# A change to a kernel

A Trainium2 kernel in Tile. Each change is traced through the code before it is run; then its result is given, and at the end why.

## The inputs

From the reference program:

~~~python
kernel_name = 'mk_conv_attn_hybrid_d2_conv_nchw96_99bd79'
~~~

The reference program's inputs, by name, type and shape:

~~~text
x: float32 [32, 96, 56, 56]
L0_conv_w1: float32 [576, 96]
L0_conv_g1: float32 [576]
L0_conv_b1: float32 [576]
L0_conv_m1: float32 [576]
L0_conv_v1: float32 [576]
L0_conv_wdw: float32 [576, 1, 3, 3]
L0_conv_gdw: float32 [576]
L0_conv_bdw: float32 [576]
L0_conv_mdw: float32 [576]
L0_conv_vdw: float32 [576]
L0_conv_w2: float32 [96, 576]
L0_conv_g2: float32 [96]
L0_conv_b2: float32 [96]
L0_conv_m2: float32 [96]
L0_conv_v2: float32 [96]
L1_attn_w1: float32 [192, 96]
L1_attn_bn1_gamma: float32 [192]
L1_attn_bn1_beta: float32 [192]
L1_attn_bn1_mean: float32 [192]
L1_attn_bn1_var: float32 [192]
L1_attn_r: float32 [192, 192]
L1_attn_i: float32 [192, 192]
L1_attn_rb: float32 [192]
L1_attn_ib: float32 [192]
L1_attn_w2: float32 [96, 192]
L1_attn_bn2_gamma: float32 [96]
L1_attn_bn2_beta: float32 [96]
L1_attn_bn2_mean: float32 [96]
L1_attn_bn2_var: float32 [96]
L1_ffn_W1: float32 [384, 96]
L1_ffn_b1: float32 [384]
L1_ffn_W2: float32 [96, 384]
L1_ffn_b2: float32 [96]
~~~

## The kernel

This version passes the check below. Parts that the changes do not touch are left out, as marked.

~~~python
import heapq
from contextlib import ExitStack
import numpy as np
import concourse.bass as bass
import concourse.tile as tile
from concourse import mybir
from concourse.masks import make_identity
from concourse._compat import with_exitstack
F32 = mybir.dt.float32
F16 = mybir.dt.float16
BF16 = mybir.dt.bfloat16
F8 = mybir.dt.float8e5
AF = mybir.ActivationFunctionType
ALU = mybir.AluOpType
PSUM = bass.MemoryType.PSUM
DRAM = bass.MemoryType.DRAM
C = 96
HD = 576
S = 56
NT = S * S
HA = 192
HF = 384
SK = 2 * S
PK = 64 + S
NP = S // 2
R = 28
XR = R + 1
W = R * S
XW = XR * S
NK = 4
G = 7
RP = R // 2
EPS = 1e-5
KD = SK + 2
TAPS = [(0, 0)] + [(a, b) for a in (-1, 0, 1) for b in (-1, 0, 1) if (a, b) != (0, 0)]
def dft_constants():
    t = 2 * np.pi / NT
    n = np.arange(S)
    g = np.arange(NP)
    sign = (-1.0) ** n
    a1 = np.zeros((S, 2, NP))
    a1[:, 0] = np.cos(t * S * np.outer(n, g))
    a1[:, 1] = -np.sin(t * S * np.outer(n, g))
    a1[:, 1, 0] = sign
    wb = np.zeros((2, S, NP, 2, S))
    for k1 in range(1, NP):
        p = t * np.outer(n, k1 + S * n)
        wb[0, :, k1, 0], wb[1, :, k1, 0] = np.cos(p), np.sin(p)
        wb[0, :, k1, 1], wb[1, :, k1, 1] = -np.sin(p), np.cos(p)
    p0 = t * S * np.outer(n, g)
    p28 = t * np.outer(n, NP + S * g)
    wb[0, :, 0, 0, :NP] = np.cos(p0)
    wb[0, :, 0, 1, :NP] = -np.sin(p0)
    wb[0, :, 0, 1, 0] = sign
    wb[1, :, 0, 0, NP:] = np.cos(p28)
    wb[1, :, 0, 1, NP:] = -np.sin(p28)
    wb /= S
    wb = wb.reshape(2, NP, 2, NP, 2, S).transpose(0, 2, 1, 3, 4, 5)
    q = t * S * np.outer(n, n)
    wc = np.zeros((2, S, 2, S))
    wc[0, :, 0], wc[1, :, 0] = np.cos(q), -np.sin(q)
    wc[0, :, 1], wc[1, :, 1] = np.sin(q), np.cos(q)
    ws = np.zeros((2, S, 2, S))
    ws[0, :NP, 0], ws[1, :NP, 0] = np.cos(p0).T, -np.sin(p0).T
    ws[1, 0, 0] = sign
    ws[0, NP:, 1], ws[1, NP:, 1] = np.cos(p28).T, -np.sin(p28).T
    wd = np.zeros((2, 2, NP, NP, 2, S))
    for pair in range(NP):
        for b in range(2):
            p = t * (S * np.outer(g, n) + (2 * pair + b) * g[:, None])
            wd[b, 0, :, pair, b] = np.cos(p)
            wd[b, 1, :, pair, b] = -np.sin(p)
            wd[b, 1, 0, pair, b] = sign
    wd = np.concatenate([wd.reshape(SK, NP, SK) / S, np.zeros((2, NP, SK))], 0)
    wd[SK] = 1.0
    token = np.arange(NT)
    ref = S * (token % S) + token // S
    phi = (NT * (ref == 0) - 1.0 - (-1.0) ** ref) / 2 / S
    wd[SK + 1] = phi.reshape(NP, SK)
    return {
        "wa": a1.reshape(S, SK // 2).astype(np.float32),
        "wb": wb.reshape(SK, NP * SK).astype(np.float32),
        "wc": wc.reshape(SK, SK).astype(np.float32),
        "ws": ws.reshape(SK, SK).astype(np.float32),
        "wd": wd.reshape(KD, NP * SK).astype(np.float32),
    }
START = {"last": 9, "front": 7, "mid": 62, "back": 98}
PACE = {"last": 3.023, "front": 0.4, "mid": 0.54, "back": 0.45}
CHAIN = 0.6
SPARSE = 0.75
FILLER = 0.23
OFF = (-4.5, 0.5, 0.5, 8.5)
AT = (3.0, 0.5)
DOUBLE = (1, 3)
TAIL = 3
class Step:
    def __init__(self, engine, cost, emit, after, take, give, late, rank, at):
        self.engine, self.cost, self.emit = engine, cost, emit
        self.take, self.give, self.late = take, give, late
        self.rank, self.at = rank, at
        self.left = len(after)
        self.next = []
        for a in after:
            a.next.append(self)
class Plan:
    LATE = {"PE": 0.23, "ACT": 0.18, "DVE": 0.15}
    WINDOW = 3.413
    LITTLE, FULL = 0.58, 0.965
    def __init__(self, free):
        self.free = dict(free)
        self.steps = []
        self.now = self.pace = 0.0
        self.window, self.share, self.slow = 0, {}, False
        self.moving = []
        self.filler, self.recent = None, []
    def stretched(self, now, work):
        at = now
        while work > 1e-9:
            w = int(at / self.WINDOW + 1e-9)
            while self.window < w:
                x = self.share.pop(self.window, 0.0) / self.WINDOW
                if x < self.LITTLE:
                    self.slow = True
                elif x >= self.FULL:
                    self.slow = False
                self.window += 1
            rate = 0.5 if self.slow else 1.0
            use = min(work / rate, max((w + 1) * self.WINDOW - at, 1e-6))
            self.share[w] = self.share.get(w, 0.0) + use
            at += use
            work -= use * rate
        return at - now
    def sparse(self, now):
        self.recent = [r for r in self.recent if r[1] > now - self.WINDOW]
        return sum(b - max(a, now - self.WINDOW) for a, b in self.recent) < SPARSE * self.WINDOW
    def moved(self, now, moves):
        size, rate, extra = moves
        start = now + 1.4
        end = start + size / rate
        self.moving = [m for m in self.moving if m[1] > start - 20]
        wait = sum(max(0.0, min(end, b) - max(start, a)) for a, b in self.moving)
        self.moving.append((start, start + 1.3 * size / rate))
        return end + wait + extra - now
    def job(self, now, pace):
        self.now, self.pace = now, pace
    def step(self, engine, cost, emit, after=(), take=(), give=(), late=None, rank=None):
        late = self.LATE.get(engine, 0.1) if late is None else late
        if rank is None:
            rank = self.now
            self.now += self.pace
        s = Step(engine, cost, emit, list(after), list(take), list(give), late, rank, len(self.steps))
        self.steps.append(s)
        return s
    def emit(self):
        ready = {s.engine: [] for s in self.steps}
        idle = dict.fromkeys(ready, True)
        for s in self.steps:
            if not s.left:
                heapq.heappush(ready[s.engine], (s.rank, s.at, s))
        events, count, left = [(0.0, 0, None, None)], 1, len(self.steps)
        work = sum(s.engine == "PE" for s in self.steps)
        while events:
            now = events[0][0]
            while events and events[0][0] <= now:
                _, _, engine, s = heapq.heappop(events)
                if engine:
                    idle[engine] = True
                elif s:
                    for b in s.give:
                        self.free[b] += 1
                    for n in s.next:
                        n.left -= 1
                        if not n.left:
                            heapq.heappush(ready[n.engine], (n.rank, n.at, n))
            for engine, heap in ready.items():
                if not idle[engine]:
                    continue
                passed, wanted = [], set()
                while heap:
                    item = heapq.heappop(heap)
                    s = item[2]
                    short = {b for b in s.take if self.free[b] < s.take.count(b)}
                    if short or wanted.intersection(s.take):
                        wanted |= short
                        passed.append(item)
                        continue
                    for b in s.take:
                        self.free[b] -= 1
                    s.emit()
                    left -= 1
                    idle[engine] = False
                    cost = self.stretched(now, s.cost) if engine == "PE" else s.cost
                    if engine == "PE":
                        self.recent.append((now, now + cost))
                        work -= 1
                    late = self.moved(now, s.late) if isinstance(s.late, tuple) else s.late
                    heapq.heappush(events, (now + cost, count, engine, None))
                    heapq.heappush(events, (now + cost + late, count + 1, None, s))
                    count += 2
                    break
                for item in passed:
                    heapq.heappush(heap, item)
                if engine == "PE" and idle[engine] and work and now > 0 and self.sparse(now):
                    self.filler()
                    idle[engine] = False
                    cost = self.stretched(now, FILLER)
                    self.recent.append((now, now + cost))
                    heapq.heappush(events, (now + cost, count, engine, None))
                    count += 1
        assert not left, "a step waits for a buffer that nothing frees"
@with_exitstack
def tile_kernel(ctx: ExitStack, tc: tile.TileContext, d: dict, out: bass.AP):
    nc = tc.nc
    nimg = d["x"].shape[0]
    x = d["x"].rearrange("i c a b -> i c (a b)")
    const = ctx.enter_context(tc.tile_pool(name="const", bufs=1))
    psa = ctx.enter_context(tc.tile_pool(name="psa", bufs=3, space=PSUM))
    psw = ctx.enter_context(tc.tile_pool(name="psw", bufs=1, space=PSUM))
    dram = ctx.enter_context(tc.tile_pool(name="scratch", bufs=2, space=DRAM))
    pw = psw.tile([128, 2, 512], F32, name="pw", tag="pw")
    def psum():
        return psa.tile([128, 2, 512], F32, name="ps", tag="ps")
    def slots(ps):
        return ps.rearrange("p j (q w) -> p (j q) w", w=128)
    def cst(shape, name, dt=F32):
        return const.tile(shape, dt, name=name, tag=name)
    def newton(o, s, v, tmp):
        nc.vector.reciprocal(o, s)
        nc.vector.tensor_mul(tmp, o, o)
        nc.vector.scalar_tensor_tensor(tmp, tmp, -0.5, v, ALU.mult, ALU.mult)
        nc.vector.scalar_tensor_tensor(o, tmp, 1.5, o, ALU.add, ALU.mult)
    w2 = ctx.enter_context(tc.tile_pool(name="w2", bufs=2))
    w1 = ctx.enter_context(tc.tile_pool(name="w1", bufs=1))
    ident = cst([128, 128], "ident")
    ident16 = cst([C, C], "ident16", F16)
    ident8 = cst([SK, SK], "ident8", F8)
    w1T = cst([C, HD], "w1T")
    w2T = cst([128, NK + 1, C], "w2T")
    wdw = cst([128, NK + 1, 9], "wdw")
    watt = cst([C + 1, HA], "watt")
    w2a = cst([128, 2, C], "w2a")
    cw = cst([128, 2, 4], "cw")
    wa = cst([PK, 64], "wa")
    wc = cst([SK, SK], "wc")
    ws = cst([SK, SK], "ws")
    b1 = cst([128, NK + 1], "b1")
# ... lines 247 to 259 left out
    scratch = [w1.tile([128, G * SK], F32, name="eo", bufs=3) for _ in range(3)]
    scratch += [w2.tile([128, G * SK], F32, name="V") for _ in range(2)]
    scratch.append(w1.tile([SK, 2 * G * SK], F32, name="wb"))
    scratch += [w2.tile([SK, G * HA], F32, name="yb") for _ in range(2)]
    used = [0] * len(scratch)
    def tmp(p, n, dt=F32):
        words = n if dt == F32 else n // 2
        t = next(j for j, v in reversed([*enumerate(scratch)]) if v.shape[0] >= p and used[j] + words <= v.shape[1])
        v = scratch[t][0:p, used[t] : used[t] + words]
        used[t] += words
        return v if dt == F32 else v.bitcast(dt)
    def load(queue, o, src):
        queue.dma_start(out=o, in_=src)
        return o
    def row(queue, name, n, p):
        return load(queue, tmp(p, n), d[name].partition_broadcast(p))
    def column(queue, at):
        with nc.allow_non_contiguous_dma(reason="96 numbers"):
            return load(queue, tmp(1, C), d["cols"][:, at : at + 1].rearrange("c o -> o c"))
# ... lines 279 to 282 left out
    make_identity(nc, ident)
    nc.gpsimd.memset(wa[:, S:], 0.0)
    nc.gpsimd.memset(xnT[0:C, :, S:64], 0.0)
    nc.gpsimd.memset(xnT[C : C + 1, :, :], 1.0)
    nc.gpsimd.memset(band, 0.0)
    nc.gpsimd.memset(hl[0][0:64, 0, :], 0.0)
    nc.gpsimd.memset(hl[1][64:128, RP, :], 0.0)
    nc.gpsimd.memset(ones, 1.0)
    def loads():
        q = nc.sync
# ... lines 293 to 322 left out
    def fetch():
        given.append(next(loads))
    def scale_of(g, v, p, n):
        s, r, w = tmp(p, n), tmp(p, n), tmp(p, n)
        nc.vector.tensor_scalar_add(v, v, EPS)
        nc.scalar.activation(r, v, AF.Sqrt)
        newton(s, r, v, w)
        nc.vector.tensor_mul(s, s, g)
        return s
    def shift_of(o, b, m, s, w):
        nc.vector.tensor_mul(w, m, s)
        nc.vector.tensor_sub(o, b, w)
# ... lines 335 to 337 left out
        j, at = divmod(128 * k, 512)
# ... lines 339 to 351 left out
    def bands(j):
        def f():
            for dc in range(3):
                for i in range(2):
                    for o in range(2):
                        dr = 2 * j - 1 + i - o
                        if abs(dr) <= 1:
                            at, to = slice(64 * i, 64 * i + 64), slice(64 * o, 64 * o + 64)
                            k = 3 * (dr + 1) + dc
                            nc.vector.tensor_scalar_mul(band[at, j, dc, to], ident[at, at], wdw[at, NK, k : k + 1])
        return f
    def second():
        g, v, b, m = given[0]
        s = scale_of(g, v, 128, C)
        sh, rest = tmp(1, C), tmp(1, C)
        shift_of(sh, b, m, s[0:1, :], rest)
        for n in range(3):
            part = tmp(1, 4 * C, BF16)
            nc.vector.tensor_copy(part.rearrange("p (q c) -> p q c", q=4), sh.unsqueeze(1).to_broadcast([1, 4, C]))
            nc.scalar.dma_start(out=shb[n : n + 1, :, :].rearrange("p q c -> p (q c)"), in_=part)
            nc.vector.tensor_sub(rest, sh, part[:, 0:C])
            sh = rest
        nc.vector.tensor_mul(w2T, w2T, s.unsqueeze(1).to_broadcast([128, NK + 1, C]))
    def attention():
        g, v, b, m = given[1]
        s1 = scale_of(g, v, C + 1, HA)
        nc.vector.tensor_mul(watt[0:C, :], watt[0:C, :], s1[0:C, :])
        mean = tmp(C, C)
        nc.vector.memset(mean, 1.0 / C)
        ps = psum()
        nc.tensor.matmul(ps[0:C, 0, 0:HA], lhsT=mean, rhs=watt[0:C, :], start=True, stop=True)
        nc.vector.tensor_sub(watt[0:C, :], watt[0:C, :], ps[0:C, 0, 0:HA])
        sh1 = tmp(C + 1, HA)
        shift_of(sh1, b, m, s1, v)
        nc.vector.tensor_copy(watt[C : C + 1, :], sh1[C : C + 1, :])
# ... lines 387 to 408 left out
    def ffn():
        f1, f2, fb, fc = given[3]
        nc.vector.tensor_copy(ident16, ident[0:C, 0:C])
        nc.vector.tensor_copy(ident8, ident[0:SK, 0:SK], saturate=False)
        nc.vector.tensor_copy(w1q, f1, saturate=False)
        nc.vector.tensor_copy(w2q, f2, saturate=False)
        for o, v, p, n in ((b1q, fb, 128, 3), (b2q, fc, C, 1)):
            v8 = tmp(p, 8, F8)[:, 0:n]
            nc.vector.tensor_copy(v8, v, saturate=False)
            nc.vector.tensor_copy(o, v8)
    xs, acc, ydr, gdr, tdr = {}, {}, {}, {}, {}
    base = [0, R - 1]
    QW = XW // 4
    HALVES = ((0, 4), (4, G))
# ... lines 423 to 430 left out
    step = plan.step
    def pe(n, m, passes):
        return passes * max(0.855 * n, 0.88 * m) / 1000
    def act(n, columns=0, source=0.05):
        return source + 0.835 * n / 1000 + 0.093 * columns
    def dve(n, fixed=0.13):
        return fixed + n / 960
    def read(n):
        return n * 4, 170e3, 1.5
    def written(n):
        return n * 4, 170e3, 3.0
    bands_set = [step("DVE", 1.2, bands(j), rank=2.0 + j) for j in range(2)]
    sets = []
    for n, (f, count) in enumerate(((second, 7), (attention, 6), (mixer, 21), (ffn, 4))):
        t = step("SP", 0.55 * count, fetch, sets[-1:], late=(150e3, 170e3, 1.5), rank=-20.0 + n)
        sets.append(step("DVE", 3.0, f, sets[-1:] + [t], rank=14.0 + 4 * n))
    second_set, mixer_set, *mid_set = sets
    def spare(name, p, n):
        t = w1.tile([128, R, S], F32, name=name, bufs={"acc": 7, "product": 3}[name])
        return t.rearrange("p r c -> p (r c)")[0:p, 0:n]
    loaded, ready, strips, taken = {}, {}, {}, {}
    def load_half(img, s):
        n = 2 * img + s
        def load():
            xs[img, s] = xs_ring[n % 3]
            at = base[s] * S
            nc.sync.dma_start(out=xs[img, s][0:C, :], in_=x[img, :, at : at + XW])
        after = []
        if n >= 3:
            i, t = divmod(n - 3, 2)
            after = [taken[i, t], strips[i, t, "hl"]]
        loaded[img, s] = step("SP", 0.1, load, after, late=read(C * XW), rank=16 * n - 24)
    def unit(img, s, k):
        n = (2 * img + s) * NK + k
# ... lines 465 to 467 left out
        def weight(dr, dc):
            at = 3 * (dr + 1) + dc + 1
            return wdw[:, k, at : at + 1]
        def expand(h):
            def mm():
                if h == 0:
                    u["hs"] = w2.tile([128, XR, S], F32, name="hs", bufs=3)
# ... lines 475 to 484 left out
            def evict():
                flat = u["hs"].rearrange("p r c -> p (r c)")
                nc.scalar.activation(
                    flat[:, 2 * h * QW : 2 * (h + 1) * QW].rearrange("p (j w) -> p j w", j=2),
                    u[h][:, :, 0:QW],
                    AF.Relu,
                    bias=b1[:, k : k + 1],
                )
            after = [loaded[img, s]] if h == 0 else [u["first"]]
            e = u["first"] = step("PE", pe(QW, 128, 4), mm, after, ["ps"] + ["hs"] * (h == 0), rank=4 * n + OFF[0] + h)
            return step("ACT", act(2 * QW, 1), evict, [e], [], ["ps"], rank=4 * n + OFF[0] + h)
        e = [expand(0), expand(1)]
        def begin():
            acc[img, s, k] = w1.tile([128, R, S], F32, name="acc", bufs=7)
            nc.scalar.activation(
                acc[img, s, k],
                u["hs"][:, o + up : o + up + R, :],
                AF.Identity,
                scale=weight(up, 0),
                bias=bd[:, k : k + 1],
            )
        def span(dr, dc):
            return max(0, -(o + dr)), min(R, XR - o - dr), max(0, -dc), S - max(0, dc)
        def product(dr):
            def f():
                ra, rb, _, _ = span(dr, 0)
                u["p", dr] = w1.tile([128, R, S], F32, name="product", bufs=3)
                nc.scalar.activation(
                    u["p", dr][:, ra:rb, :], u["hs"][:, ra + o + dr : rb + o + dr, :], AF.Copy, scale=weight(dr, 0)
                )
            return f
        def tap(dr, dc):
            def f():
                ra, rb, ca, cb = span(dr, dc)
                src = u["hs"][:, ra + o + dr : rb + o + dr, ca + dc : cb + dc]
                dst = acc[img, s, k][:, ra:rb, ca:cb]
                nc.vector.scalar_tensor_tensor(dst, src, weight(dr, dc), dst, ALU.mult, ALU.add)
            return f
        def add(to, dr):
            def f():
                ra, rb, _, _ = span(dr, 0)
                t = acc[img, s, k] if to is None else u["p", to]
                nc.gpsimd.dma_start(
                    out=t[:, ra:rb, :].rearrange("p r c -> p (r c)"),
                    in_=u["p", dr][:, ra:rb, :].rearrange("p r c -> p (r c)"),
                    accum_op=ALU.add,
                )
            return f
        def finish():
            nc.scalar.activation(acc[img, s, k], acc[img, s, k], AF.Relu)
        t = step("ACT", act(W, 2, 0.09), begin, e, ["acc"], rank=4 * n + OFF[1])
        c = [step("ACT", act(W, 1, 0.09), product(0), e, ["product"], rank=4 * n + AT[0])]
        rest = [q for q in TAPS[1:] if q != (up, 0)]
        if k in DOUBLE:
            rest.remove((-up, 0))
            c.append(step("ACT", act(W, 1, 0.09), product(-up), e, ["product"], rank=4 * n + AT[1]))
        for at, q in enumerate(rest):
            last = q == rest[-1]
            t = step("DVE", dve(W - 28, 0.16), tap(*q), [t] + c * last, [], ["hs"] * last, rank=4 * n + OFF[2] + at * 3.5 / len(rest))
        if k in DOUBLE:
            c = [step("POOL", 1.0, add(0, -up), c, [], ["product"], late=(W * 128 * 4, 200e3, 0.0), rank=4 * n + AT[1])]
        t = step("POOL", 1.0, add(None, 0), [t] + c, [], ["product"], late=(W * 128 * 4, 200e3, 0.0), rank=4 * n + 3)
        ready[img, s, k] = step("ACT", act(W, 0, 0.09), finish, [t], rank=4 * n + OFF[3])
    def last_channels(img, s):
        plan.job(32 * img + 16 * s + START["last"], PACE["last"])
        u = {}
        H = hl[s]
        row = R * s - base[s]
        whole = slice(1 - s, RP + 1 - s)
        def expand():
            xv = xs[img, s].rearrange("p (r c) -> p r c", c=S)
            u["e"] = psum()
            def mm(i, j, at, n):
                a = row + at
                nc.tensor.matmul(
                    u["e"][64 * i : 64 * i + 64, j, (0 if n == 7 else 392) : (392 if n == 7 else 448)],
                    lhsT=w1T[:, NK * 128 :],
                    rhs=xv[0:C, a : a + 2 * n - 1 : 2, :],
                    start=True,
                    stop=True,
                )
            for j in range(2):
                for i in range(2):
                    mm(i, j, 2 * (whole.start + 7 * j) - 1 + i, 7)
            if s == 0:
                mm(1, 0, 0, 1)
            else:
                mm(0, 1, 2 * RP - 1, 1)
        def evict():
            bias = b1[:, NK : NK + 1]
            nc.scalar.activation(
                H[:, whole, :].rearrange("p (j r) c -> p j (r c)", j=2), u["e"][:, :, 0:392], AF.Relu, bias=bias
            )
            at = slice(64 - 64 * s, 128 - 64 * s)
            nc.scalar.activation(
                H[at, RP * s, :], u["e"][at, s, 392:448], AF.Relu, bias=bias[at, :]
            )
        e = step("PE", pe(392, 128, 4) + 0.12, expand, [loaded[img, s]], ["ps", f"hl{s}"])
        strips[img, s, "hl"] = e
        a = step("ACT", act(784, 1) + act(S, 1), evict, [e], [], ["ps"])
        def tap(o, j, t, dc, rows=slice(None), **k):
            pv = u["d"][64 * t : 64 * t + 64, o, 0 : 7 * S].rearrange("p (r c) -> p r c", c=S)
            ca, cb = max(0, -dc), S - max(0, dc)
            q = 7 * t + j
            nc.tensor.matmul(
                pv[:, :, ca:cb],
                lhsT=band[rows, j, dc + 1, 64 * o : 64 * o + 64],
                rhs=H[rows, q : q + 7, ca + dc : cb + dc],
                skip_group_check=True,
                **k,
            )
        def strip(o):
            def f():
                if o == 0:
                    acc[img, s, NK] = w1.tile([128, RP, S], F32, name="al", bufs=2)
                    u["d"] = psum()
                for dc in (0, -1, 1):
                    for t in range(2):
                        tap(o, o, t, dc, start=(dc == 0), stop=False)
            return f
        def edges():
            for dc in (0, -1, 1):
                for t in range(2):
                    for o in range(2):
                        tap(o, 1 - o, t, dc, slice(64 * o, 64 * o + 64), start=False, stop=(dc == 1))
        def finish():
            nc.scalar.activation(
                acc[img, s, NK].rearrange("p (r o) c -> p o r c", o=2),
                u["d"][:, :, 0 : 7 * S].rearrange("p o (r c) -> p o r c", c=S),
                AF.Relu,
                bias=bd[:, NK : NK + 1],
            )
        t = step("PE", pe(7 * S, 128, 6), strip(0), [a] + bands_set, ["ps", "al"])
        t = step("PE", pe(7 * S, 128, 6), strip(1), [t])
        t = [step("PE", pe(7 * S, 128, 6), edges, [t], [], [f"hl{s}"])]
        strips[img, s] = step("ACT", act(14 * S, 1), finish, t, [], ["ps"])
    def chain(t, steps, **tokens):
        for n, f in enumerate(steps):
            take = tokens.get("take", []) if n == 0 else []
            give = tokens.get("give", []) if n == len(steps) - 1 else []
            t = [step("DVE", 0.08, f, t, take, give, rank=plan.now)]
            plan.now += CHAIN * plan.pace
        return t
    def norm(u, tag, n, p, after, shift, take, give):
        stt = nc.vector.scalar_tensor_tensor
        def sums():
            if "spare" in u:
                at = G * C
                u["st"] = u["spare"][:, at : at + 6 * n].rearrange("p (q v) -> p q v", v=6)
                at += 6 * n
                u["w"], u["sd"], u["d"], u["r"], *m = (u["spare"][:, at + n * v : at + n * v + n] for v in range(5))
            else:
                u["st"] = w2.tile([p, n, 6], F32, name=f"st{tag}")
                u["w"], u["sd"], u["d"], u["r"], *m = (
                    w2.tile([p, n], F32, name=f"{v}{tag}") for v in ("w", "sd", "d", "r") + ("m",) * shift
                )
            u["m"] = m[0] if shift else None
            for q in range(G):
                nc.vector.bn_stats(u["st"][:, q, :], u["t"][:, q, :])
        def more():
            for q in range(G, n):
                nc.vector.bn_stats(u["st"][:, q, :], u["t"][:, q, :])
        def both(name, at, op):
            return lambda: nc.vector.tensor_tensor(u[name], u["st"][:, :, at], u["st"][:, :, at + 3], op)
        def root():
            nc.scalar.activation(u["sd"], u["w"], AF.Sqrt, scale=1.0 / C)
        t = [step("DVE", 1.12, sums, after, take)]
        if n > G:
            t.append(step("DVE", 1.12, more, t))
        first = [both("d", 1, ALU.subtract), both("w", 2, ALU.add)] + [both("m", 1, ALU.add)] * shift
        t = chain(t, first[:1]) + [s for f in first[1:] for s in chain(t, [f])]
        t = chain(
            t,
            [
                lambda: stt(u["d"], u["d"], C / 4.0, u["d"], ALU.mult, ALU.mult),
                lambda: stt(u["w"], u["d"], C * EPS, u["w"], ALU.add, ALU.add),
            ],
        )
        t = [step("ACT", 0.1, root, t)]
        last = [
            lambda: nc.vector.reciprocal(u["r"], u["sd"]),
            lambda: nc.vector.tensor_mul(u["d"], u["r"], u["r"]),
            lambda: stt(u["d"], u["d"], -0.5 / C, u["w"], ALU.mult, ALU.mult),
            lambda: stt(u["r"], u["d"], 1.5, u["r"], ALU.add, ALU.mult),
        ]
        if shift:
            last.append(lambda: stt(u["m"], u["m"], -0.5, u["r"], ALU.mult, ALU.mult))
        return chain(t, last, give=give)
    sent, turns = {}, {}
    def front(img, s):
        plan.job(32 * img + 16 * (s + 1) + START["front"], PACE["front"])
        u = {}
        x0 = (R * s - base[s]) * S
        def conv(i):
            def f():
                if i == 0:
                    if s == 0:
                        ydr[img] = dram.tile([2, NP, S, HA], F32, name="ydr", bufs=4)
                        tdr[img] = dram.tile([2, SK, RP * C], F32, name="tdr", bufs=4)
                    u["t"] = w1.tile([SK, RP, C], F32, name="xt")
                def add(n, t, src, rhs, rows=slice(None), **k):
                    nc.tensor.matmul(
                        u["pw"][0:SK, t, n % 4, 0:C],
                        lhsT=src[rows, (G * t + n) * SK : (G * t + n + 1) * SK],
                        rhs=rhs,
                        skip_group_check=True,
                        **k,
                    )
                if i % 4 == 0:
                    u["pw"] = pw[:, :, 0 : 4 * C].rearrange("p t (q c) -> p t q c", c=C)
                    n = min(4, G - i)
                    for t in range(2):
                        for m in range(i, i + n):
                            src = xs[img, s][:, x0 : x0 + W]
                            add(m, t, src, ident[0:C, 0:C], start=(m == i), stop=False, is_transpose=True)
                        nc.tensor.matmul(
                            u["pw"][0:SK, t, 0:n, 0:C],
                            lhsT=ones,
                            rhs=shb[:, 0:n, :],
                            start=False,
                            stop=False,
                            skip_group_check=True,
                        )
                for t in range(2):
                    for k in range(NK):
                        src = acc[img, s, k].rearrange("p r c -> p (r c)")
                        add(i, t, src, w2T[:, k, :], start=False, stop=False)
                if i in (3, 6):
                    last = acc[img, s, NK].rearrange("p r c -> p (r c)")
                    for n in range(i - i % 4, i + 1):
                        for t in range(2):
                            rows = slice(64 * t, 64 * t + 64)
                            nc.tensor.matmul(
                                u["pw"][0:SK, t, n % 4, 0:C],
                                lhsT=last[rows, n * SK : (n + 1) * SK],
                                rhs=w2T[rows, NK, :],
                                start=False,
                                stop=True,
                                skip_group_check=True,
                            )
            return f
        def evict(a, b):
            def f():
                nc.scalar.activation(
                    u["t"].rearrange("p (t i) c -> p t i c", t=2)[:, :, a:b, :],
                    u["pw"][0:SK, :, 0 : b - a, 0:C],
                    AF.Copy,
                )
            return f
        def keep():
            nc.sync.dma_start(out=tdr[img][s], in_=u["t"].rearrange("p q c -> p (q c)"))
        t = [ready[img, s, k] for k in range(NK)] + [strips[img, s], second_set]
        ev = []
        for i in range(G):
            n = min(4, G - i) if i % 4 == 0 else 0
            cost = pe(C, SK, 16) + n * (pe(C, SK, 2) + 0.13)
            if i in (3, 6):
                cost += pe(C, SK, 2 * (i % 4 + 1))
            t = [
                step(
                    "PE",
                    cost,
                    conv(i),
                    t,
                    ["pw"] * (i % 4 == 0) + ["xt"] * (i == 0) + ["ydr", "tdr"] * (s == 0 and i == 0),
                    (["acc"] * 4 + ["al"]) * (i == G - 1),
                )
            ]
            if i in (3, 6):
                a = i - i % 4
                ev.append(step("ACT", act((i + 1 - a) * 2 * C), evict(a, i + 1), t, [], ["pw"]))
        taken[img, s] = t[0]
        sent[img, s] = step("SP", 0.1, keep, ev, late=written(2 * SK * G * C))
        t = norm(u, "a", RP, SK, ev, False, ["norma"], [])
        for j in range(2):
            mixer_in(img, s, j, u, t)
    def mixer_in(img, s, j, v, after):
        h = 2 * s + j
        u = {}
        def scale():
            at = slice(G * j, G * j + G)
            u["xn"] = w1.tile([SK, G, C], F32, name="xn", tag="brief", bufs=3)
            nc.vector.tensor_mul(u["xn"], v["t"][:, at, :], v["r"][:, at].unsqueeze(2).to_broadcast([SK, G, C]))
        t = step("DVE", dve(G * C, 0.06), scale, after + [sent[img, s]] * j + [mixer_set], ["brief"], ["norma", "xt"] * j)
        def turn():
            u["ps"] = psum()
            pv = slots(u["ps"])
            for q in range(G):
                nc.tensor.transpose(pv[0:C, q, 0:SK], u["xn"][:, q, :], ident[0:SK, 0:SK])
        def turned():
            nc.scalar.activation(
                xnT[0:C, :, :].rearrange("p q (b w) -> p q b w", b=2)[:, :, :, 0:S],
                slots(u["ps"])[0:C, 0:G, 0:SK].rearrange("p q (b w) -> p q b w", b=2),
                AF.Copy,
            )
        t = step("PE", pe(SK, C, G), turn, [t], ["ps", "xnT"], ["brief"])
        t = step("ACT", act(G * SK), turned, [t], [], ["ps"])
        def project(i, a, b):
            def f():
                u["p", i] = psum()
                u["z", i] = w2.tile([PK, 4, HA], F32, name="z")
                pv = u["p", i].rearrange("p j (q w) -> p (j q) w", w=256)
                for q in range(a, b):
                    nc.tensor.matmul(
                        pv[0:PK, q - a, 0:HA],
                        lhsT=xnT[:, q, 0:PK],
                        rhs=watt,
                        start=True,
                        stop=True,
                    )
            return f
        def bend(i, a, b):
            def f():
                pv = u["p", i].rearrange("p j (q w) -> p (j q) w", w=256)
                nc.scalar.activation(u["z", i][:, 0 : b - a, :], pv[0:PK, 0 : b - a, 0:HA], AF.Relu)
            return f
        def spread():
            u["ya"] = w1.tile([PK, 2, 4, HA], F32, name="ya")
            for b in range(2):
                u["y", b] = psum()
            for j in range(2):
                for b in range(2):
                    at = slice(64 * b, 64 * b + S)
                    for c in range(2):
                        z = u["z", c]
                        rhs = z[at, 2 * j - c : 2 * j - c + 2, :] if c == 0 or j else z[at, 0:1, :].to_broadcast([S, 2, HA])
                        n = 64 - 8 * c
                        nc.tensor.matmul(
                            u["y", b][64 * c : 64 * c + n, j, 0 : 2 * HA], lhsT=wa[at, 0:n], rhs=rhs, start=True, stop=True
                        )
        def gather(b):
            def f():
                nc.scalar.activation(
                    u["ya"][:, b, :, :].rearrange("p (j q) h -> p j (q h)", j=2),
                    u["y", b][0:PK, :, 0 : 2 * HA],
                    AF.Copy,
                )
            return f
        ends = []
        for i, (a, b) in enumerate(HALVES):
            n = b - a
            p = step("PE", pe(HA, SK, 2 * n), project(i, a, b), [t], ["ps", "z"], ["xnT"] * i)
            ends.append(step("ACT", act(n * HA), bend(i, a, b), [p], [], ["ps"]))
        p = step("PE", pe(2 * HA, 64, 4), spread, ends, ["ps", "ps", "ya"], ["z", "z"])
        ends = [step("ACT", act(4 * HA), gather(b), [p], [], ["ps"]) for b in range(2)]
        def send():
            yv = ydr[img].rearrange("ri g (b p) h -> b (ri g) (p h)", b=2)
            for b in range(2):
                for c in range(2):
                    at = (h * G + 4 * c) * HA
                    nc.sync.dma_start(
                        out=yv[b, :, at : at + (4 - c) * HA],
                        in_=u["ya"][64 * c : 64 * c + S, b, c:4, :].rearrange("p q h -> p (q h)"),
                    )
        sent[img, "y", h] = step("SP", 0.3, send, ends, [], ["ya"], late=written(SK * G * HA))
    def mid(img, half):
        g0 = 2 * G * half
        last = img == nimg - 1 and half == 1
        plan.job(32 * img + START["mid"] + 16 * half, PACE["mid"])
        u = {}
        def matrix():
            if last:
                u["wb"] = spare("acc", SK, 2 * G * SK).rearrange("p (k m) -> p k m", m=SK)
            else:
                u["wb"] = w1.tile([SK, 2 * G, SK], F32, name="wb")
            nc.sync.dma_start(
                out=u["wb"].rearrange("p k m -> p (k m)"), in_=d["wb"][:, g0 * SK : (g0 + 2 * G) * SK]
            )
        def load(t):
            def f():
                if last:
                    u["yb", t] = spare("acc", SK, G * HA).rearrange("p (g h) -> p g h", h=HA)
                else:
                    u["yb", t] = w2.tile([SK, G, HA], F32, name="yb")
                for ri in range(2):
                    nc.sync.dma_start(
                        out=u["yb", t][S * ri : S * (ri + 1), :, :],
                        in_=ydr[img][ri, g0 + G * t : g0 + G * (t + 1)].rearrange("g p h -> p g h"),
                    )
            return f
        after = [sent[img, "y", h] for h in range(4)] + mid_set
        WB, YB = ("acc", "acc") if last else ("wb", "yb")
        w = step("SP", 0.1, matrix, after[:1], [WB], late=read(2 * G * SK * SK))
        yb = [
            step("SP", 0.1, load(t), after, [YB], ["ydr"] * (half and t), late=read(SK * G * HA))
            for t in range(2)
        ]
        def spread(part):
            def f():
                u["V", part] = w2.tile([128, G, 2, S], F32, name="V")
                u["eo", part] = w1.tile([128, G, 2, S], F32, name="eo", bufs=3)
                u["X", part] = psum()
                pv = slots(u["X", part])
                for q in range(G):
                    for s in range(2) if part == 2 else (part,):
                        if part == 2:
                            o, lhsT = pv[64 * s : 64 * s + 64, q, 0:SK], u["yb", s][:, q, 128:HA]
                        else:
                            o, lhsT = pv[:, q, 0:SK], u["yb", s][:, q, 0:128]
                        nc.tensor.matmul(o, lhsT=lhsT, rhs=u["wb"][:, G * s + q, :], start=True, stop=True)
            return f
        real = half == 0
        def weigh(part):
            def f():
                j = part // 2
                rd, im, rb, ib = (cw[:, j, n : n + 1] for n in range(4))
                V = u["V", part]
                Xv = slots(u["X", part])[:, 0:G, 0:SK].rearrange("p q (r w) -> p q r w", r=2)
                nc.scalar.activation(V[:, :, 0, :], Xv[:, :, 1, :], AF.Identity, scale=im, bias=rb)
                nc.scalar.activation(V[:, :, 1, :], Xv[:, :, 0, :], AF.Identity, scale=im, bias=ib)
                if real and part != 1:
                    u["real", part] = w1.tile([128, 2], F32, name=f"real{j}")
                    nc.scalar.activation(u["real", part], Xv[:, 0, :, 0], AF.Relu, scale=rd, bias=rb)
            return f
        def combine(part, op):
            def f():
                rd = cw[:, part // 2, 0:1]
                X = slots(u["X", part])[:, 0:G, 0:SK]
                V = u["V", part].rearrange("p q r w -> p q (r w)")
                to = V
                if op == ALU.subtract:
                    to = u["b", part] = w1.tile([128, G, SK], F32, name="sb", tag="brief", bufs=3)
                nc.vector.scalar_tensor_tensor(to, X, rd, V, ALU.mult, op)
            return f
        def bend(part):
            def f():
                nc.scalar.activation(u["V", part], u["V", part], AF.Relu)
            return f
        def fold(part):
            def f():
                j = part // 2
                a, e = u["V", part], u["eo", part]
                b = u["b", part].rearrange("p q (r w) -> p q r w", r=2)
                nc.vector.scalar_tensor_tensor(
                    e[:, :, 0, :], b[:, :, 0, :], m2rb[:, j : j + 1], a[:, :, 0, :], ALU.max, ALU.add
                )
                nc.vector.scalar_tensor_tensor(
                    e[:, :, 1, :], b[:, :, 1, :], 0.0, a[:, :, 1, :], ALU.min, ALU.add
                )
            return f
        def place(part):
            def f():
                n = 64 if part == 2 else 128
                nc.vector.tensor_copy(u["eo", part][0:n, 0, :, 0], u["real", part][0:n, :])
            return f
        folds = []
        for part in (0, 2, 1):
# ... lines 932 to 934 left out
            t = step(
                "PE",
                cost,
                spread(part),
# ... lines 939 to 942 left out
            t = step("ACT", 2 * act(392, 2) + 0.24 * r, weigh(part), [t])
            t = step("DVE", dve(784), combine(part, ALU.subtract), [t])
            t = step("DVE", dve(784), combine(part, ALU.add), [t], [], ["ps"])
            t = step("ACT", act(784, 0, 0.09), bend(part), [t])
            t = step("DVE", 2 * dve(392, 0.1), fold(part), [t], [], ["V", "brief"])
            folds.append(step("DVE", 0.08, place(part), [t]) if r else t)
        def half_project():
            for t in range(2):
# ... lines 951 to 961 left out
        def project(t):
            def f():
                for q in range(G):
                    nc.tensor.matmul(
                        slots(u["P", t])[0:SK, q, 0:C],
                        lhsT=u["eo", t][:, q, :, :].rearrange("p r w -> p (r w)"),
                        rhs=w2a[:, 0, :],
                        start=False,
                        stop=True,
                        skip_group_check=True,
                    )
            return f
        def projected(t):
            def f():
                u["p", t] = w1.tile([SK, G * C], F32, name="pj", tag="brief", bufs=3)
                nc.scalar.activation(
                    u["p", t].rearrange("p (q c) -> p q c", c=C), slots(u["P", t])[0:SK, 0:G, 0:C], AF.Copy
                )
            return f
        n = G * C // 2
        def invert(t):
            def f():
                p = u["p", t]
                ps = u["I", t] = psum()
                if half == 0 and t == 0:
                    nc.tensor.matmul(ps[0:SK, 0, 0:C], lhsT=ws, rhs=p[:, 0:C], start=True, stop=True)
                    nc.tensor.matmul(ps[0:SK, 0, C:n], lhsT=wc, rhs=p[:, C:n], start=True, stop=True)
                else:
                    nc.tensor.matmul(ps[0:SK, 0, 0:n], lhsT=wc, rhs=p[:, 0:n], start=True, stop=True)
                nc.tensor.matmul(ps[0:SK, 1, 0:n], lhsT=wc, rhs=p[:, n:], start=True, stop=True)
            return f
        def inverted(t):
            def f():
                if (img, "g") not in sent:
                    gdr[img] = dram.tile([NP, SK, C], F32, name="gdr", bufs=3)
                    sent[img, "g"] = True
                u["g", t] = w1.tile([SK, G * C], F32, name="gc", tag="brief", bufs=3)
                nc.scalar.activation(
                    u["g", t].rearrange("p (j w) -> p j w", j=2), u["I", t][0:SK, :, 0:n], AF.Copy
                )
            return f
        def send(t):
            def f():
                gv = gdr[img].rearrange("p (b ri g) c -> ri (p b) (g c)", b=2, ri=2)
                at = (g0 + G * t) * C
                for ri in range(2):
                    nc.sync.dma_start(out=gv[ri, :, at : at + G * C], in_=u["g", t][S * ri : S * (ri + 1), :])
            return f
        turns.setdefault(img, [])
        t0 = step("PE", pe(C, SK, 2 * G) + 0.1, half_project, folds, ["ps", "ps"], ["eo"])
        for t in range(2):
            p = step("PE", pe(C, SK, 2 * G), project(t), [t0], ["brief"], ["eo"])
            p = step("ACT", act(G * C), projected(t), [p], [], ["ps"])
            take = ["ps", "brief"] + ["gdr"] * (half == 0 and t == 0)
            p = step("PE", pe(n, SK, 4), invert(t), [p] + turns[img], take, ["brief"])
            turns[img] = [p]
            p = step("ACT", act(G * C), inverted(t), [p], [], ["ps"])
            sent[img, "g", half, t] = step("SP", 0.2, send(t), [p], [], ["brief"], late=written(SK * G * C))
    def back(img, h):
        plan.job(32 * img + START["back"] + 8 * h, PACE["back"])
        u = {}
        n = G * SK // 2
        tail = img >= nimg - TAIL
        last = img == nimg - 1 and h >= 2
        TT, NF = ("product", []) if last else ("tt", ["normf"])
        def matrix():
            u["wd"] = w1.tile([KD, G * SK], F32, name="wd")
            nc.sync.dma_start(out=u["wd"], in_=d["wd"][:, G * SK * h : G * SK * (h + 1)])
        def load():
            nc.sync.dma_start(
                out=gd[0:SK, :, :], in_=gdr[img][G * h : G * (h + 1)].rearrange("q p c -> p q c")
            )
        def residual():
            if last:
                u["spare"] = spare("product", SK, R * S)
                u["t"] = u["spare"][:, 0 : G * C].rearrange("p (q c) -> p q c", c=C)
            else:
                u["t"] = w2.tile([SK, G, C], F32, name="tt")
            nc.sync.dma_start(out=u["t"].rearrange("p q c -> p (q c)"), in_=tdr[img][h // 2, :, G * C * (h % 2) : G * C * (h % 2 + 1)])
        after = [sent[img, "g", half, t] for half in range(2) for t in range(2)]
        loads = [
            step("SP", 0.1, matrix, after[:1], ["wd"], late=read(KD * G * SK)),
            step("SP", 0.1, load, after, ["gd"], ["gdr"] * (h == 3), late=read(SK * G * C)),
        ]
        res = step(
            "SP", 0.1, residual, after[:1] + [sent[img, h // 2]], [TT], ["tdr"] * (h == 3), late=read(SK * G * C)
        )
        def spread():
            u["ps"] = psum()
            pv = slots(u["ps"])
            for q in range(G):
                nc.tensor.matmul(
                    pv[0:SK, q, 0:C], lhsT=u["wd"][:, SK * q : SK * (q + 1)], rhs=gd[:, q, :], start=True, stop=True
                )
        def add():
            nc.vector.tensor_add(u["t"], u["t"], slots(u["ps"])[0:SK, 0:G, 0:C])
        t = step("PE", pe(C, SK, 2 * G), spread, loads + [res], ["ps"], ["wd", "gd"])
        t = step("DVE", dve(G * C, 0.06), add, [t], [], ["ps"])
        t = norm(u, "f", G, SK, [t], True, NF, [])
        def quantize(a, b):
            def f():
                if a == 0:
                    u["u8"] = w1.tile([SK, G, C], F8, name="u8")
                for q in range(a, b):
                    o, t, r, m = u["u8"][:, q, :], u["t"][:, q, :], u["r"][:, q : q + 1], u["m"][:, q : q + 1]
                    if tail:
                        nc.vector.tensor_scalar(o, t, r, m, ALU.mult, ALU.add, saturate=False)
                    else:
                        nc.scalar.activation(o, t, AF.Identity, scale=r, bias=m, saturate=False)
            return f
        engine, cost = ("DVE", 0.16) if tail else ("ACT", 0.36)
        t = step(engine, 4 * cost, quantize(0, 4), t, ["u8"])
        t = step(engine, 3 * cost, quantize(4, G), [t], [], NF)
        def turn():
            u["ps"] = psum()
            pv = slots(u["ps"])
            for q in range(G):
                nc.tensor.matmul(pv[0:C, q, 0:SK], lhsT=u["u8"][:, q, :], rhs=ident8, start=True, stop=True)
        def turned():
            u["uT"] = w1.tile([C, G * SK], F8, name="uT")
            nc.scalar.activation(
                u["uT"].rearrange("p (q w) -> p q w", w=SK),
                slots(u["ps"])[0:C, 0:G, 0:SK],
                AF.Copy,
                saturate=False,
            )
        t = step("PE", 0.4, turn, [t], ["ps", "uT"], ["u8"])
        t = step("ACT", act(G * SK), turned, [t], [], ["ps"])
        def inner(c):
            def f():
                if c == 0:
                    u["h8"] = w1.tile([128, 3, G * SK], F8, name="h8")
                u["h", c] = w2.tile([128, G * SK], F16, name="h16")
# ... lines 1095 to 1104 left out
        def copied(c):
            def f():
                nc.scalar.activation(u["h", c].rearrange("p (j w) -> p j w", j=2), u["H", c][:, :, 0:n], AF.Copy)
            return f
        def bend(c):
            def f():
                nc.vector.tensor_scalar(u["h", c], u["h", c], b1q[:, c : c + 1], 0.0, ALU.add, ALU.max)
            return f
        def quantized(c):
            def f():
                if tail:
                    nc.vector.tensor_copy(u["h8"][:, c, :], u["h", c], saturate=False)
                else:
                    nc.scalar.activation(u["h8"][:, c, :], u["h", c], AF.Copy, saturate=False)
            return f
        ends = []
        for c in range(3):
            p = step("PE", 0.38, inner(c), [t], ["ps", "h16"] + ["h8"] * (c == 0), ["uT"] * (c == 2))
            t = p
            p = step("ACT", act(784), copied(c), [p], [], ["ps"])
            p = step("DVE", 0.34, bend(c), [p])
            engine, cost = ("DVE", 0.34) if tail else ("ACT", act(784, 0, 0.09))
            ends.append(step(engine, cost, quantized(c), [p], [], ["h16"]))
        def outer():
            u["y"] = w1.tile([C, G * SK], F16, name="y16")
            u["ps"] = psum()
            for j in range(2):
                for c in range(3):
                    nc.tensor.matmul(
                        u["ps"][0:C, j, 0:n],
                        lhsT=w2q[:, c, :],
                        rhs=u["h8"][:, c, n * j : n * (j + 1)],
                        start=(c == 0),
                        stop=(c == 2),
                    )
        def rounded():
            nc.scalar.activation(u["y"].rearrange("p (j w) -> p j w", j=2), u["ps"][0:C, :, 0:n], AF.Copy)
        def shift():
            nc.vector.tensor_scalar_add(u["y"], u["y"], b2q)
        def total():
            u["o"] = w1.tile([C, G, SK], F32, name="o", tag="brief", bufs=3)
# ... lines 1146 to 1162 left out
        def copied_out():
            nc.scalar.activation(u["o"], slots(u["ps"])[0:C, 0:G, 0:SK], AF.Copy)
        def store():
            nc.sync.dma_start(
                out=out[img, :, G * SK * h : G * SK * (h + 1)], in_=u["o"].rearrange("p q w -> p (q w)")
            )
        t = step("PE", 1.0, outer, ends, ["ps", "y16"], ["h8"])
        t = step("ACT", act(784), rounded, [t], [], ["ps"])
        t = step("DVE", 0.34, shift, [t])
        t = step("PE", 1.08, total, [t], ["ps", "brief"], [TT, "y16"])
        t = step("ACT", 0.97, copied_out, [t], [], ["ps"])
        step("SP", 0.1, store, [t], [], ["brief"], late=written(C * G * SK))
    for i in range(nimg):
        for s in range(2):
# ... lines 1177 to 1185 left out
    def filler():
        nc.tensor.matmul(pw[:, 0, 4 * C :], lhsT=ident, rhs=ident, start=False, stop=False, skip_group_check=True)
# ... lines 1188 to 1191 left out
def layouts(i):
    def f32(a):
        return np.ascontiguousarray(np.asarray(a))
    def hidden(v):
        v = np.asarray(v)
        return np.concatenate([v, v[NK * 128 :]], 0).reshape((NK + 1, 128) + v.shape[1:]).swapaxes(0, 1)
# ... lines 1198 to 1202 left out
    given = {
        "x": np.asarray(i["x"]).swapaxes(2, 3),
        "w1T": np.asarray(i[p + "w1"]).T,
        "w2T": np.asarray(i[p + "w2"]).T,
        "wdw": hidden(wdw),
        "bn": np.stack(bn, 1),
# ... lines 1209 to 1211 left out
        "a_w1T": np.asarray(i[a + "w1"]).T,
        "a_w2T": np.asarray(i[a + "w2"]).T,
        "a_g1": i[a + "bn1_gamma"],
        "a_b1": i[a + "bn1_beta"],
# ... lines 1216 to 1227 left out
def kernel(**inputs):
# ... lines 1229 to 1233 left out
    aps = {
        k: nc.dram_tensor(f"in_{k}_dram", v.shape, mybir.dt.from_np(v.dtype), kind="ExternalInput").ap()
# ... lines 1236 to 1238 left out
    out = nc.dram_tensor("out_0_dram", (nimg, C, NT), F32, kind="ExternalOutput").ap()
# ... lines 1240 to 1245 left out
~~~

## The check

Each version is built for the chip and then run in the instruction-level simulator with its race detector on. The run must end, and the outputs must be finite and agree with the reference within bounds. A version can fail by a data race, a semaphore race, a deadlock, NaN or inf, wrong values, a read of memory that it has not written, or a refusal by the build. The simulator fills memory that was never written with NaN and refuses most reads of bytes that still belong to an earlier tile. Tile gives a tile its slot at its first write; tiles of one tag take their slots in the order in which the code first writes them, while other ready work may be reordered; a deadlock over slots is found when the kernel is built.

## Change 1, to the kernel above

~~~diff
--- before.py
+++ after.py
@@ -632,11 +632,11 @@
                 at = G * C
                 u["st"] = u["spare"][:, at : at + 6 * n].rearrange("p (q v) -> p q v", v=6)
                 at += 6 * n
-                u["w"], u["sd"], u["d"], u["r"], *m = (u["spare"][:, at + n * v : at + n * v + n] for v in range(5))
+                u["w"], u["d"], u["r"], *m = (u["spare"][:, at + n * v : at + n * v + n] for v in range(4))
             else:
                 u["st"] = w2.tile([p, n, 6], F32, name=f"st{tag}")
-                u["w"], u["sd"], u["d"], u["r"], *m = (
-                    w2.tile([p, n], F32, name=f"{v}{tag}") for v in ("w", "sd", "d", "r") + ("m",) * shift
+                u["w"], u["d"], u["r"], *m = (
+                    w2.tile([p, n], F32, name=f"{v}{tag}") for v in ("w", "d", "r") + ("m",) * shift
                 )
             u["m"] = m[0] if shift else None
             for q in range(G):
@@ -647,7 +647,7 @@
         def both(name, at, op):
             return lambda: nc.vector.tensor_tensor(u[name], u["st"][:, :, at], u["st"][:, :, at + 3], op)
         def root():
-            nc.scalar.activation(u["sd"], u["w"], AF.Sqrt, scale=1.0 / C)
+            nc.gpsimd.tensor_scalar(u["r"], u["w"], 1.0 / C, -0.5, ALU.mult, ALU.pow)
         t = [step("DVE", 1.12, sums, after, take)]
         if n > G:
             t.append(step("DVE", 1.12, more, t))
@@ -660,16 +660,11 @@
                 lambda: stt(u["w"], u["d"], C * EPS, u["w"], ALU.add, ALU.add),
             ],
         )
-        t = [step("ACT", 0.1, root, t)]
-        last = [
-            lambda: nc.vector.reciprocal(u["r"], u["sd"]),
-            lambda: nc.vector.tensor_mul(u["d"], u["r"], u["r"]),
-            lambda: stt(u["d"], u["d"], -0.5 / C, u["w"], ALU.mult, ALU.mult),
-            lambda: stt(u["r"], u["d"], 1.5, u["r"], ALU.add, ALU.mult),
-        ]
+        t = [step("POOL", 1.0, root, t, late=0.3)]
+        last = []
         if shift:
             last.append(lambda: stt(u["m"], u["m"], -0.5, u["r"], ALU.mult, ALU.mult))
-        return chain(t, last, give=give)
+        return chain(t, last, give=give) if last else t
     sent, turns = {}, {}
     def front(img, s):
         plan.job(32 * img + 16 * (s + 1) + START["front"], PACE["front"])
~~~

### Trace

1. The hunks, in order.
- Hunk 1a, spare branch of `norm.sums`: `sd` goes, and `range(5)` becomes `range(4)`. It touches offsets inside one `product` tile.
- Hunk 1b, other branch: the `w2` tiles `sda` and `sdf` vanish. `w`, `d`, `r` and an optional `m` stay.
- Hunk 2, `root`: a ScalarE Sqrt from `w` into `sd` becomes `nc.gpsimd.tensor_scalar(u["r"], u["w"], 1.0 / C, -0.5, ALU.mult, ALU.pow)`.
- Hunk 3: the step moves from ACT to POOL with cost 1.0 and late 0.3. Four DVE steps go, `last` starts empty, and the return depends on `last`.

2. Unpacking. `norm` is called from `front` with shift False and `spare` absent. The generator then yields `("w","d","r") + ("m",)*False`, three tiles, so `*m` is empty and `u["m"] = None`. From `back`, shift is True, so there are four tiles and `m[0]` exists. In the spare branch `range(4)` gives w, d, r, m. That branch is reached only from `back` with `last`, where shift is always True, so four values are right.

3. Offsets in the spare branch. `at = 7*96 = 672`, and `st` takes 42 words to 714. Then w is 714..720, d 721..727, r 728..734 and m 735..741. `spare("product", SK, R*S)` holds 1568 words. `u["t"]` covers 0..671, so nothing overlaps.

4. Does any reader of `sd` remain? Its writer was the old `root` and its reader was `nc.vector.reciprocal(u["r"], u["sd"])`. Both are gone. The printed users after `norm` read only `v["r"]`, `u["r"]`, `u["m"]` and `t`.

5. Who writes `r` before its first read? Formerly the reciprocal did; now `root` writes all n columns. In `front`, n = RP = 14, and `scale` reads `v["r"][:, 0:7]` and `[:, 7:14]`, all covered. In `back`, n = 7, and `quantize` reads columns 0 to 6. The tile has p = SK = 112 partitions and the operation uses the whole view. No column stays NaN.

6. Is `w` complete at `root`? The `front` path does `sums`, `more`, then `both("d",1,subtract)` and `both("w",2,add)`. Next, `stt(d, d, 24, d, mult, mult)` gives 24·d², and `stt(w, d, C*EPS, w, add, add)` gives M2even + M2odd + 24·d² + C·EPS. With 48 elements in each half, the between-halves term is 96·(d/2)² = 24·d², so w = C·(var + eps). `root` is after that step through `t`.

7. Does the new formula give the old value? The old path took sd = sqrt(w/C), r = 1/sd, then r·(1.5 − 0.5·r²·w/C), one Newton step towards (w/C)^-0.5. The new one forms (w · 1/96) ** -0.5 directly, in the operand order op0 = mult, op1 = pow. The base is at least about 1e-5, since the M2 terms and the square are non-negative, so the power gives neither inf nor NaN. Removing Newton loses nothing when the power is near fp32 accuracy. `m` is the sum of the two half means, and `m * -0.5 * r` is −mean·r as before. FP8 rounding in `quantize` might flip on isolated near-ties, which is a small effect.

8. Is `d` needed later? The old path reused it as a temporary; nothing printed reads it after `w` is formed.

9. Legality on GpSimd. Input and output are both SBUF tiles from `w2` or `w1`, never PSUM, and the Trainium skill's page on PSUM bars GpSimd only from PSUM. Both are fp32, so there is no cast and no low-precision accumulation. The positional form (out, in, scalar, scalar, op, op) matches `nc.vector.tensor_scalar(o, t, r, m, ALU.mult, ALU.add)` in `quantize`, with immediates here. The Trainium skill does not say whether the power operation is accepted on this engine. That stays the residual risk, and no printed line makes it fail.

10. Ordering across engines. `w` is written by DVE and read by POOL; `r` is written by POOL and read by DVE, and in non-tail `back` by ACT as `scale=r`. All are tile accesses inside Tile, which derives the semaphores from access history. The GpSimd page of the Trainium skill warns about one Pool instruction reading partitions that another core wrote in the preceding one. Here `w` comes from DVE, and Pool does not read back `r`, so the case does not arise.

11. Neighbours on the Pool queue. The others are the accumulating DMAs of `add` and the setup work, such as the memsets. A `root` might sit behind an `add` whose wait is on DVE taps. Could DVE in turn wait for that `root`? `Plan.emit` emits a step only after its predecessors' modelled end, so each `add` follows its taps in emission and each `root` follows its `w`. Reads of `r` come after `root`. Every queue therefore follows one topological order, and a cycle through queue order does not form from these steps.

12. Slots. `r` in `w2` has bufs=2, and its first writer changed engine. The `norma` token is still taken at `sums` and given by the j=1 `scale`, the last reader of `r`; `normf` is given after `quantize(4, G)`. The initial counts stand in omitted lines. The new first write of `r` comes no earlier than the step that takes the token, and readers are unchanged, so slot reuse has the same bound. Footprint shrinks by the `sd` tiles: 2·14·4 + 2·7·4 bytes of data before padding.

13. Does an empty `last` drop a token or return a wrong type? `chain` with an empty list would lose `give`, but both callers pass `give = []`. `front` receives the list `[root step]`, and `after + [sent[img, s]] * j + [mixer_set]` concatenates lists. `back` gets a one-element list from `chain` and passes it as `after`. Both types fit.

14. Plan ranks. `step` with rank None still adds one pace, as the ACT step did. Four chain increments vanish: 4·0.6·0.4 = 0.96 in `front` and 1.08 in `back`, so later ranks shift earlier by about one unit against a job spacing of 8 to 16. Could that strand the `brief` or `ps` tokens? `invert` holds one `brief` while taking another. Other holders such as `xn` free theirs after `ps`, which evictions return, and `o` and `gc` free theirs after stores. A small shift exposes no concrete cycle, though the full simulation cannot be run by hand. `"POOL"` is already an engine key of `ready`, from `add`, and `late=0.3` is a plain number, so `moved` is not called.

15. Weighing. Unpacking, coverage, arithmetic, tokens and ordering all close. The riskiest new access is the Pool write of `u["r"]` read by DVE in `scale`. It is closed by `t = [step("POOL", 1.0, root, t, late=0.3)]` feeding `after`, with Tile tracking the tile. Left over are acceptance of the power operation on GpSimd and a rank-induced token stall, neither shown by a line. The forecast is a pass.

Verdict before the run: it passes the check (chance of passing: 84 in 100).

### Result

The version was refused by the build.

~~~text
AssertionError: tensor_scalar on nc.gpsimd: op0=mult and op1=pow must each be one of bypass, add, subtract, mult, max, min, is_equal, is_gt, is_ge, is_le, is_lt, the Pool engine's TENSOR_SCALAR op set (neuron-cc: NCC_IXCG966 "Instruction engine check failed (Pool)"; a bit-vector op pair is a Vector-engine-only form there, NCC_IBIR766). not_equal and the bit-vector ops run on nc.vector.tensor_scalar; divide, pow, mod and abs_max on neither engine's tensor_scalar
  line 1236, in kernel: tile_kernel(tc, aps, out)
  line 1186, in tile_kernel: plan.emit()
  line 189, in emit: s.emit()
  line 650, in root: nc.gpsimd.tensor_scalar(u["r"], u["w"], 1.0 / C, -0.5, ALU.mult, ALU.pow)
~~~

## Trying a fix

The build refuses `nc.gpsimd.tensor_scalar(u["r"], u["w"], 1.0 / C, -0.5, ALU.mult, ALU.pow)` in `root`. Of its two operators `mult` is in the list that the message prints and `pow` is not; the message adds that `pow` runs on neither engine's `tensor_scalar`, so moving the line to DVE would not help. That line of change 1 set the fault off, and no other printed line uses `ALU.pow`. Step 9 left this acceptance as a risk. A repair has to supply (w/C)^-0.5 from accepted operations. Sqrt can write `u["r"]` itself and the reciprocal can work in place, so `sd` stays removed. The Newton step, r·(1.5 − 0.5·r²·w/C), needs only products and a mult/add pair, so it can stay on POOL, with `d` free as the temporary.

~~~diff
--- before.py
+++ after.py
@@ -648,5 +648,10 @@
             return lambda: nc.vector.tensor_tensor(u[name], u["st"][:, :, at], u["st"][:, :, at + 3], op)
         def root():
-            nc.gpsimd.tensor_scalar(u["r"], u["w"], 1.0 / C, -0.5, ALU.mult, ALU.pow)
+            nc.scalar.activation(u["r"], u["w"], AF.Sqrt, scale=1.0 / C)
+        def refine():
+            nc.gpsimd.tensor_tensor(u["d"], u["r"], u["r"], ALU.mult)
+            nc.gpsimd.tensor_tensor(u["d"], u["d"], u["w"], ALU.mult)
+            nc.gpsimd.tensor_scalar(u["d"], u["d"], -0.5 / C, 1.5, ALU.mult, ALU.add)
+            nc.gpsimd.tensor_tensor(u["r"], u["r"], u["d"], ALU.mult)
         t = [step("DVE", 1.12, sums, after, take)]
         if n > G:
@@ -661,5 +666,7 @@
             ],
         )
-        t = [step("POOL", 1.0, root, t, late=0.3)]
+        t = [step("ACT", 0.1, root, t)]
+        t = chain(t, [lambda: nc.vector.reciprocal(u["r"], u["r"])])
+        t = [step("POOL", 1.0, refine, t, late=0.3)]
         last = []
         if shift:
~~~

No `pow` is left; `mult` and `add` are both in the printed list. The order is Sqrt, reciprocal, refinement, each step after the one before, and every operand is an fp32 view in SBUF with the same partitions. No tile or token is added, and `w` and `d` stay inside the `norma` or `normf` span, or in the spare branch inside the `product` tile. New risks are the Pool form of `tensor_tensor`, its in-place operands, and shifted plan ranks that could strand a token. All look small, so a pass is likely. Chance of passing: 85 in 100.

The patched version passed the check.

The run confirms that the build takes the new chain and that its outputs pass; it shows nothing of a chip, where the patched version was not run. The patch cures the fault for the check. It gives up the single Pool operation: Sqrt is back on ScalarE and the reciprocal on DVE, while `sd` stays gone. The Newton step does not "stay" on Pool, as the try has it: before the change it ran on DVE, change 1 had dropped it, and the patch puts it on Pool. It could also go back to DVE. Neither hunk was run alone.

## Why change 1 failed

The rule that decides the case is the operator list of `nc.gpsimd.tensor_scalar`, and it comes from the build's message. It is applied while the instruction is being created, so shapes, values and order play no part. Before the change the root was a Sqrt on ScalarE followed by a reciprocal and products on DVE, so this operator was never asked for.

On a chip. The build refuses this version, so no program exists and nothing reaches a chip.

The trace in hindsight. Step 9 went wrong. It accepted the call because its operands were fp32 in SBUF and its positional form matched `quantize`. That line uses `ALU.mult, ALU.add` on `nc.vector`, so it supports neither the power operation nor Pool. The step named the acceptance as a residual risk, and step 15 forecast a pass over it. The printed code gave a hint: the kernel's own inverse roots go through `AF.Sqrt`, `reciprocal` and a Newton step.

Step 11 argues from the planner's order alone. The run of change 1 does not test that conclusion, since the build stops first, and the patched version has a different chain of steps. Step 10's remark that Pool does not read back `r` holds for the patched version too, where DVE writes the `r` that Pool reads and Pool writes `r` last. There Pool does read back `d`, which it wrote, on the same partitions. Steps 4 and 5, on the readers of `sd` and the coverage of `r`, hold but do not bear on the refusal.

To carry over. When a change moves arithmetic to another engine's `tensor_scalar`, or gives a `tensor_scalar` a new ALU op, check each ALU op against that engine's accepted set, apart from operand memory and dtype. An op that no other printed line uses, such as `ALU.pow` here, may still be legal, but no line of the kernel vouches for it, so it needs that check most.
